# A change to a kernel

A Trainium2 kernel in raw Bass. Each change is traced through the code before it is run; then its result is given, and at the end why.

## The inputs

From the reference program:

~~~python
kernel_name = 'mk_conv_preact_d2_conv_nchw64_r2_4a0ae2'
~~~

The reference program's inputs, by name, type and shape:

~~~text
x: float32 [16, 32, 112, 112]
L1_conv_gn1_w: float32 [32]
L1_conv_gn1_b: float32 [32]
L1_conv_conv1_w: float32 [32, 33, 3, 3]
L1_conv_conv1_b: float32 [32]
L1_conv_gn2_w: float32 [32]
L1_conv_gn2_b: float32 [32]
L1_conv_conv2_w: float32 [32, 33, 3, 3]
L1_conv_conv2_b: float32 [32]
L1_conv_gn3_w: float32 [32]
L1_conv_gn3_b: float32 [32]
~~~

## The kernel

This version passes the check below. Parts that the changes do not touch are left out, as marked.

~~~python
from contextlib import ExitStack
import numpy as np
import concourse.bass as bass
from concourse import mybir
F32 = mybir.dt.float32
F16 = mybir.dt.float16
I32 = mybir.dt.int32
ALU = mybir.AluOpType
ACT = mybir.ActivationFunctionType
AX_X = mybir.AxisListType.X
RMAX = bass.bass_isa.ReduceOp.max
C = 32
H = 112
NA = H // 2
NB = NA + 1
PADA = NA + 2
PB = NB + 1
SLOTS = 2
STEPS = 6
DT = 1.0 / STEPS
EPS = 1e-5
BANKS = 5
TILES1 = [8] + [7] * 7
TILES2 = [8] * 7
PARTS_A = [14] * 4
PARTS_B = [14, 14, 14, 15]
NP = 4
CQ = C // 2
NBATCH = CQ // 4
PIECE = CQ * H * H // 128
Z1, Z2, Y, IZ, IY, X0 = range(6)
MID, FOUR, FIVE, LAST_MID, LAST = range(5)
STATS = {
    MID: [(Z1, 0), (Z1, 1), (X0, 0), (Z2, 0), (Y, 0), (Z2, 1), (Y, 1)],
    FOUR: [(Z1, 0), (Z1, 1), (Z2, 0), (Y, 0), (Z2, 1), (Y, 1), (IZ, 0)],
    FIVE: [(Z1, 0), (IZ, 1), (Z1, 1), (IY, 0), (Z2, 0), (IY, 1), (Z2, 1)],
    LAST_MID: [(Z1, 0), (Z1, 1), (Z2, 0), (Y, 0), (Z2, 1), (Y, 1)],
    LAST: [(Z1, 0), (Z1, 1), (Z2, 0), (Z2, 1)],
}
POSTS = {k: [e for e in v if e[0] != X0] for k, v in STATS.items()}
PRES = {MID: [(Z1, 0), (Z1, 1), (Z2, 0), (Z2, 1)],
        FOUR: [(Z1, 0), (Z1, 1), (Z2, 0), (IZ, 0), (Z2, 1)],
        FIVE: [(Z1, 0), (IZ, 1), (Z1, 1), (Z2, 0), (Z2, 1)],
        LAST_MID: [(Z1, 0), (Z1, 1), (Z2, 0), (Z2, 1)],
        LAST: [(Z1, 0), (Z1, 1), (Z2, 0), (Z2, 1)]}
START_PLAN = {(0, 1): (0,), (0, 2): (1,), (0, 5): (2,), (1, 2): (3,), (1, 4): (6,)}
NPOST = 4
NHALF_STEPS = 10
MEAN, E2, MS, ES, VAR, VE, RSTD, SC, BI = range(9)
G1, B1, G2, B2, G3, B3, CB1, CB2 = range(8)
LO_ROW = 32
def offsets(rows):
    return [sum(rows[:k]) for k in range(len(rows))]
def dct_matrix():
    k = np.arange(H)[:, None].astype(np.float64)
    m = np.arange(H)[None, :].astype(np.float64)
    d = np.cos(np.pi * (2.0 * m + 1.0) * k / (2.0 * H))
    scale = np.full((H, 1), np.sqrt(2.0 / H))
    scale[0, 0] = np.sqrt(1.0 / H)
    return (scale * d).astype(np.float32)
def constants():
    d = dct_matrix()
    dct = np.stack([d.T, d.T.reshape(H, NA, 2).transpose(0, 2, 1).reshape(H, H)], axis=1)
    p = np.arange(128)
    same = (p[:, None] % C == p[None, :] % C).astype(np.float32)
    mats = np.zeros((128, 3, 128), np.float32)
    mats[:, 0] = same / 4
    mats[:, 1] = same / (H * H)
    mats[:, 2] = 0.5 / H
    coef = np.zeros((128, 2, 4, 128), np.float32)
    for conv in range(2):
        for q in range(4):
            rx, ry = q // 2, q % 2
            top, left = (ry == 1, rx == 1) if conv == 0 else (ry == 0, rx == 0)
            for ky in range(3):
                for kx in range(3):
                    row = [0.0] * 8
                    if top and ky == 0:
                        row[0] = -1.0
                        row[1] = float(left and kx == 0)
                        row[2] = float(not left and kx == 2)
                    if not top and ky == 2:
                        row[3] = -1.0
                        row[4] = float(left and kx == 0)
                        row[5] = float(not left and kx == 2)
                    row[6] = -float(left and kx == 0)
                    row[7] = -float(not left and kx == 2)
                    coef[3 * ky + kx, conv, q, 0:8] = row
                    coef[3 * ky + kx, conv, q, LO_ROW:LO_ROW + 8] = row
    ind = np.zeros((128, RIM), np.float16)
    for n, at in ((NB, RIM1), (NA, RIM2)):
        for base in (0, LO_ROW):
            ind[base, at:at + n] = 1
            ind[base + 1, at] = 1
            ind[base + 2, at + n - 1] = 1
            ind[base + 3, at + n:at + 2 * n] = 1
            ind[base + 4, at + n] = 1
            ind[base + 5, at + 2 * n - 1] = 1
    for base in (0, LO_ROW):
        ind[base + 6, RIMC::2] = 1
        ind[base + 7, RIMC + 1::2] = 1
    return dct, mats, coef, ind
RIM1, RIM2, RIMC = 0, 2 * NB, 2 * NB + 2 * NA
RIM = RIMC + 16
def build(nc, x, wt, w0, par, dct_c, mats_c, coef_c, ind_c, x1d, yd, out):
    B = x.shape[0]
    GROUPS = B // SLOTS
    NHALF = 2 * B
    HALVES = 2 * SLOTS
    with ExitStack() as ctx:
        def sb(name, shape, dt=F32):
            return ctx.enter_context(nc.sbuf_tensor(name, shape, dt))
        def pb(name):
            return ctx.enter_context(nc.psum_tensor(name, [128, 512], F32))
        def sem(name):
            return ctx.enter_context(nc.semaphore(name))
        y = [sb(f"y{s}", [128, NA * NA]) for s in range(SLOTS)]
        z = [sb(f"z{s}", [128, (NB + 1) * NB]) for s in range(SLOTS)]
        ha = [sb(f"ha{s}", [128, 2, PADA * PADA], F16) for s in range(SLOTS)]
        hb = [sb(f"hb{s}", [128, 2, (NB + 1) * PB], F16) for s in range(SLOTS)]
        xa = [sb(f"xa{s}", [128, NA * NA]) for s in range(SLOTS)]
        bn = [sb(f"bnt{s}", [128, 10, 6]) for s in range(SLOTS)]
# ... lines 123 to 132 left out
        m0 = sb("m0", [H, 6, 2 * CQ])
        bn0b = sb("bn0b", [H, CQ, 6])
        m0b = sb("m0b", [H, 6, 2 * CQ])
        fin = sb("fin", [128, 3, PIECE])
        xsb = fin[:].rearrange("p a n -> p (a n)")[0:H, 0:CQ * H].rearrange("h (c w) -> h c w", c=CQ)
        xnb = fin[:].rearrange("p a n -> p (a n)")[0:H, CQ * H:2 * CQ * H].rearrange("h (c w) -> h c w", c=CQ)
        x1b = y[1][0:H, 0:CQ * H].rearrange("h (c r j) -> h c r j", c=CQ, r=2)
        FIRST, SECOND = (xs[:], xn[:], x1s[:], bn0[:], m0[:]), (xsb, xnb, x1b, bn0b[:], m0b[:])
        w1 = sb("w1", [128, 4, 2, 128], F16)
        w2 = sb("w2", [128, 4, 2, 128], F16)
        rim_w = sb("rim_w", [128, 2, STEPS, 128], F16)
        rim_i = sb("rim_i", [128, RIM], F16)
        cbias = sb("cbias", [128, 2, STEPS])
        dct = sb("dct", [H, 2, H])
        mats = sb("mats", [128, 3, 128])
        prm = sb("prm", [128, 8])
        gb = sb("gb", [128, 8])
        half = sb("half", [128, CQ])
        epsc = sb("epsc", [128, 2])
        last_shift = sb("last_shift", [128, SLOTS])
        bias_now = sb("bias_now", [128, 2])
        zero = sb("zero", [128, 1])
        ones = sb("ones", [128, 1])
        cps = [pb(f"cps{i}") for i in range(BANKS)]
        sps = pb("sps")
        tps = pb("tps")
        xps = pb("xps")
        setup_in = sem("setup_in")
        s_set = sem("s_set")
        s_max = sem("s_max")
        s_rimps = sem("s_rimps")
        set_done = sem("set_done")
        pool_set = sem("pool_set")
        tile_done = sem("tile_done")
        evac_done = sem("evac_done")
        bn_done = sem("bn_done")
        pre_done = sem("pre_done")
        stat_done = sem("stat_done")
        stat_read = sem("stat_read")
        post_done = sem("post_done")
        pow_done = sem("pow_done")
        r_done = sem("r_done")
        hi_done = sem("hi_done")
        lo_done = sem("lo_done")
        rim_zero = sem("rim_zero")
        sp_gate = sem("sp_gate")
        bias_set = sem("bias_set")
        dve_gate = sem("dve_gate")
        pool_gate = sem("pool_gate")
        pz = sem("pz")
        yup_done = sem("yup_done")
        sq_done = sem("sq_done")
        fin_done = sem("fin_done")
        y_out = [sem(f"y_out{s}") for s in range(SLOTS)]
        y_new = [sem(f"y_new{s}") for s in range(SLOTS)]
        xa_in = [sem(f"xa_in{s}") for s in range(SLOTS)]
        ibn_done = sem("ibn_done")
        y0_done = sem("y0_done")
        isq_done = sem("isq_done")
        shift_set = sem("shift_set")
        xs_in = sem("xs_in")
        xsb_in = sem("xsb_in")
        s_m0 = sem("s_m0")
        pow0 = sem("pow0")
        s_xn = sem("s_xn")
        s_xnb = sem("s_xnb")
        t_done = sem("t_done")
        ts_done = sem("ts_done")
        xp_done = sem("xp_done")
        x1_done = sem("x1_done")
        x1_out = sem("x1_out")
        x1b_out = sem("x1b_out")
        fin_in = sem("fin_in")
        add_done = sem("add_done")
        out_done = sem("out_done")
        x1_tail = sem("x1_tail")
        y_tail = [sem(f"y_tail{s}") for s in range(SLOTS)]
        add_tail = [sem(f"add_tail{s}") for s in range(SLOTS)]
        out_tail = sem("out_tail")
        def tiles_before(g, s):
            return 8 + 30 * (STEPS * g + s)
        def parts_before(g, s):
            return 2 * NP + 4 * NP * (STEPS * g + s)
        def events_before(table, first, g, s, kind):
            mid, four, five = (len(table[k]) for k in (MID, FOUR, FIVE))
            if kind in (LAST_MID, LAST):
                in_group = len(table[LAST_MID]) * s
            else:
                in_group = 4 * mid + four if kind == FIVE else mid * s
            return first + (4 * mid + four + five) * g + in_group
        def stats_before(g, s, kind):
            return events_before(STATS, HALVES + 2 * SLOTS, g, s, kind)
        def posts_before(g, s, kind):
            return events_before(POSTS, 2 * SLOTS, g, s, kind)
        def pres_before(g, s, kind):
            return events_before(PRES, SLOTS, g, s, kind)
        def first_place(n):
            return n - SLOTS
        def tail_sum(engine, slot, k):
            def piece(t, at=0):
                return t[:, at:at + PIECE]
            o = piece(z[slot], k * PIECE).rearrange("p (n j r) -> p n r j", j=NA, r=2)
            a = piece(xa[slot], k * PIECE).rearrange("p (n r j) -> p n r j", j=NA, r=2)
            b = tail_y(slot, k).rearrange("p (n r j) -> p n r j", j=NA, r=2)
            engine.tensor_tensor(o, a, b, ALU.add).then_inc(add_tail[slot], 1)
        def tail_y(slot, k):
            return fin[:, k, :] if slot == 0 else y[0][:, k * PIECE:(k + 1) * PIECE]
        x_half = x.rearrange("b (f c) h w -> (b f) h c w", f=2)
        x1_half = x1d.rearrange("b (f c) h r j -> (b f) h c (r j)", f=2)
# ... lines 242 to 244 left out
        def grid_a_in_dram(t, b, q):
            rx, ry = q // 2, q % 2
            v = t.rearrange("b c (i e) r j -> b e r c i j", e=2)
            if isinstance(b, int):
                return v[b, ry, rx]
            return v[bass.ds(b, 1), ry, rx].rearrange("b c i j -> (b c) i j")
        def col(t, slot, kind, k, n=1):
            return t[:, slot, kind, k:k + n]
        block = ctx.enter_context(nc.Block())
        @block.sync
        def _(sp):
            def setup_loads():
                for dst, src in ((prm, par), (mats, mats_c), (rim_i, ind_c)):
                    sp.dma_start(dst[:], src).then_inc(setup_in, 16)
                sp.dma_start(z[0][:, 0:2 * 9 * C], wt).then_inc(setup_in, 16)
                sp.dma_start(z[1][:, 0:256], w0).then_inc(setup_in, 16)
                sp.dma_start(z[1][:, 256:256 + 1024], coef_c).then_inc(setup_in, 16)
                sp.dma_start(dct[:], dct_c).then_inc(setup_in, 16)
            def load_half(index, n):
                sp.wait_ge(x1_done, NBATCH * n + 1)
                sp.dma_start(xs[:], x_half[bass.ds(index, 1)].rearrange("a h c w -> (a h) c w")).then_inc(xs_in, 16)
            def load_first(image, k):
                dst, arrived = ((xs[:], xs_in), (xsb, xsb_in))[k]
                sp.dma_start(dst, x_half[2 * image + k]).then_inc(arrived, 16)
            def store_first(image, k):
                src, left = ((x1s[:], x1_out), (x1b, x1b_out))[k]
                sp.dma_start(x1_half[2 * image + k], src.rearrange("h c r j -> h c (r j)")).then_inc(left, 16)
            def store_half(n):
                sp.wait_ge(x1_done, NBATCH * (n + 1) + 1)
                sp.dma_start(x1_half[bass.ds(n, 1)].rearrange("a h c w -> (a h) c w"),
                             x1s[:].rearrange("h c r j -> h c (r j)")).then_inc(x1_out, 16)
            def load_start(slot, b):
                for q in range(4):
                    sp.dma_start(xa[slot][q * C:(q + 1) * C, :].rearrange("c (i j) -> c i j", j=NA),
                                 grid_a_in_dram(x1d, b, q)).then_inc(xa_in[slot], 16)
            def new_state(slot, n):
                sp.wait_ge(y0_done, n)
                sp.dma_start(y[slot][:], xa[slot][:]).then_inc(y_new[slot], 16)
            def last_piece(g, n):
                at = bass.ds((n + NHALF - HALVES) % NHALF, 1)
                sp.wait_ge(out_done, 16 * n + 16)
                sp.sem_inc(sp_gate, 1)
                sp.wait_ge(isq_done, SLOTS * (g + 1) + 1)
                sp.dma_start(fin[:, 0, :], x1_piece[at].rearrange("a p n -> (a p) n")).then_inc(fin_in, 16)
                sp.dma_start(fin[:, 1, :], y_piece[at].rearrange("a p n -> (a p) n")).then_inc(fin_in, 16)
                sp.wait_ge(add_done, n + 2)
                sp.dma_start(out_piece[at].rearrange("a p n -> (a p) n"),
                             fin[:, 2, :]).then_inc(out_done, 16)
            sp.sem_inc(out_done, 16 * (HALVES + 1))
            sp.sem_inc(fin_in, 32 * HALVES)
            sp.sem_inc(x1_out, 16)
            load_first(0, 0)
            load_first(0, 1)
# ... lines 298 to 310 left out
            def store_state(g, slot):
                sp.wait_ge(fin_done, 2 * (SLOTS * g + slot + 1))
                for q in range(4):
                    sp.dma_start(grid_a_in_dram(yd, g * SLOTS + slot, q),
                                 y[slot][q * C:(q + 1) * C, :].rearrange("c (i j) -> c i j", j=NA)
                                 ).then_inc(y_out[slot], 16)
            LG = GROUPS - 1
            with sp.Fori(0, LG) as g:
# ... lines 319 to 326 left out
                for slot in range(SLOTS):
                    store_state(g, slot)
                    sp.wait_ge(y_out[slot], 64 * g + 64)
                    sp.sem_inc(sp_gate, 1)
                    new_state(slot, SLOTS * (g + 1) + slot + 1)
            with sp.Fori(0, HALVES) as s:
# ... lines 333 to 340 left out
            def state_back(slot):
                sp.wait_ge(y_out[slot], 64 * GROUPS)
                for k in range(2):
                    sp.dma_start(tail_y(slot, k), y_piece[LG * HALVES + 2 * slot + k]).then_inc(y_tail[slot], 16)
            def results(slot):
                for k in range(2):
                    sp.wait_ge(add_tail[slot], k + 1)
                    sp.dma_start(out_piece[LG * HALVES + 2 * slot + k], z[slot][:, k * PIECE:(k + 1) * PIECE]
                                 ).then_inc(out_tail, 16)
# ... lines 350 to 361 left out
        def _(pool):
            def rsqrt(slot, kind, n):
                pool.wait_ge(post_done, NPOST * n + 2)
                nc.gpsimd.tensor_tensor(col(small, slot, kind, RSTD), col(small, slot, kind, VE),
                                        half[:, 0:1], ALU.pow).then_inc(pow_done, 1)
            def zero_rim(slot, lo, rim, own):
                v = hb[slot][:].rearrange("p l (i j) -> p l i j", j=PB)
                for k, (r0, rows) in enumerate(zip(offsets(PARTS_B), PARTS_B)):
                    part, first, last = slice(r0, r0 + rows), slice(0, 1), slice(NB - 1, NB)
                    places = [(0, 64, part, first), (64, 128, part, last)]
                    if k == 0:
                        places += [(0, 32, first, slice(0, NB)), (64, 96, first, slice(0, NB))]
                    if k == NP - 1:
                        places += [(32, 64, last, slice(0, NB)), (96, 128, last, slice(0, NB))]
                    pool.wait_ge(lo_done, lo + k + 1)
                    pool.sem_inc(pool_gate, 1)
                    for m, (p0, p1, ri, rj) in enumerate(places):
                        ins = nc.gpsimd.memset(v[p0:p1, :, ri, rj], 0.0)
                        if m < len(places) - 1:
                            ins.then_inc(pz, 1)
                            own = own + 1
                            pool.wait_ge(pz, own)
                        else:
                            ins.then_inc(rim_zero, 1)
                            pool.wait_ge(rim_zero, rim + k + 1)
                        pool.sem_inc(pool_gate, 1)
            def per_channel(v):
                return v.rearrange("p (c o) -> p c o", o=1).broadcast_to([H, CQ, H])
            def half_rsqrt(n, m):
                pool.wait_ge(s_m0, NHALF_STEPS * (n + 1))
                nc.gpsimd.tensor_tensor(m[:, 4, 0:CQ], m[:, 3, CQ:2 * CQ], half[0:H, :], ALU.pow).then_inc(pow0, 1)
            def centre_half():
                nc.gpsimd.tensor_tensor(xn[:], xs[:], per_channel(m0[:, 2, 0:CQ]), ALU.subtract).then_inc(s_xn, 1)
            def scale_half(n):
                pool.wait_ge(s_xn, 2 * first_place(n) + 1)
                pool.wait_ge(pow0, n + 1)
                nc.gpsimd.tensor_tensor(xn[:], xn[:], per_channel(m0[:, 4, 0:CQ]), ALU.mult).then_inc(s_xn, 1)
            def last_add(n):
                pool.wait_ge(fin_in, 32 * n + 32)
                o = fin[:, 2, :].rearrange("p (n j r) -> p n r j", j=NA, r=2)
                a = fin[:, 0, :].rearrange("p (n r j) -> p n r j", j=NA, r=2)
                b = fin[:, 1, :].rearrange("p (n r j) -> p n r j", j=NA, r=2)
                nc.gpsimd.tensor_tensor(o, a, b, ALU.add).then_inc(add_done, 1)
            def setup():
                for slot in range(SLOTS):
                    pool.memset(z[slot][:, NB * NB:], 0.0).then_inc(pool_set, 1)
                    pool.memset(ha[slot][:], 0.0).then_inc(pool_set, 1)
                pool.wait_ge(s_max, 1)
                for conv in range(2):
                    nc.gpsimd.partition_all_reduce(epsc[:, conv:conv + 1], small[:, 0, conv, 0:1], 128, RMAX
                                                   ).then_inc(pool_set, 1)
            pool.memset(half[:], -0.5).then_inc(pool_set, 1)
            pool.wait_ge(pool_set, 1)
            pool.sem_inc(add_done, HALVES + 1)
            for image in range(SLOTS):
                half_rsqrt(2 * image, m0)
# ... lines 418 to 424 left out
            for slot in range(SLOTS):
                rsqrt(slot, IZ, 2 * slot)
                rsqrt(slot, IY, 2 * slot + 1)
            PZ = 8
            def step(g, s, kind):
                lo, rim = parts_before(g, s), 2 * NP * (STEPS * g + s)
                own = 2 * PZ * (STEPS * g + s)
                first = posts_before(g, s, kind)
                for n, (what, slot) in enumerate(POSTS[kind]):
                    rsqrt(slot, what, first + n)
                    if what == Z1:
                        zero_rim(slot, lo + NP * slot, rim + NP * slot, own + PZ * slot)
                    if kind == MID and (what, slot) == (Z2, 0):
                        half_rsqrt(HALVES * (g + 1) + s, m0)
                        centre_half()
                    if kind == MID and (what, slot) == (Y, 0):
                        scale_half(HALVES * (g + 1) + s)
                if kind == MID:
                    with pool.If(g > 0):
                        last_add(g * HALVES + s)
# ... lines 445 to 459 left out
        def _(act):
            def set_bias(conv, t, n):
                src = cbias[:, conv, t:t + 1] if isinstance(t, int) else cbias[:, conv, bass.ds(t, 1)]
                nc.scalar.activation(bias_now[:, conv:conv + 1], src, ACT.Identity).then_inc(bias_set, 1)
                act.wait_ge(bias_set, n + 1)
            def evacuate(slot, conv, k, i, n):
                rows = (TILES1, TILES2)[conv]
                width = (NB, NA)[conv]
                r0, r = offsets(rows)[k], rows[k]
                act.wait_ge(tile_done, n + i + 1)
                nc.scalar.activation(z[slot][:, r0 * width:(r0 + r) * width], cps[i % BANKS][:, 0:r * width],
                                     ACT.Identity, bias=bias_now[:, conv:conv + 1]).then_inc(evac_done, 1)
            def activate(slot, kind, k):
                if kind == Z1:
                    lo = offsets(PARTS_B)[k] * NB
                    n = PARTS_B[k] * NB
                else:
                    lo = offsets(PARTS_A)[k] * NA
                    n = PARTS_A[k] * NA
                src = {Z1: z, Y: y, IY: xa}[kind][slot]
                nc.scalar.activation(z[slot][:, lo:lo + n], src[:, lo:lo + n], ACT.Relu,
                                     bias=col(small, slot, kind, BI), scale=col(small, slot, kind, SC)
                                     ).then_inc(r_done, 1)
            def start_state(slot, n, post):
                act.wait_ge(post_done, post)
                nc.scalar.activation(xa[slot][:], xa[slot][:], ACT.Identity, bias=col(small, slot, IZ, BI),
                                     scale=col(small, slot, IZ, SC), accum_out=isum[:, slot, 0:1]
                                     ).then_inc(y0_done, 1)
            def start_squares(slot, n, adds=None):
                act.wait_ge(y0_done, n + 1)
                act.wait_ge(isq_done, n + 1)
                unread = z[1][:, 0:NA * NA]
                if adds is not None:
                    act.wait_ge(add_done, adds)
                    unread = fin[:, 0:2, :].rearrange("p a n -> p (a n)")
                nc.scalar.activation(unread, xa[slot][:], ACT.Square,
                                     accum_out=isum[:, slot, 1:2]).then_inc(isq_done, 1)
            def batch_copy(b, n):
                act.wait_ge(t_done, n + 1)
                nc.scalar.copy(ts[:, b % 2, :, :].rearrange("p c k -> p (c k)"), tps[0:H, 0:4 * H]
                               ).then_inc(ts_done, 1)
# ... lines 501 to 524 left out
                def posted(what, slot):
                    return NPOST * (posts_before(g, s, kind) + POSTS[kind].index((what, slot)) + 1)
                def final_state(slot, k):
                    act.wait_ge(yup_done, yup + NP * slot + 2 * k + 2)
                    act.wait_ge(post_done, posted(Z2, slot))
                    lo, m = k * NA * NA // 2, NA * NA // 2
                    nc.scalar.activation(y[slot][:, lo:lo + m], y[slot][:, lo:lo + m], ACT.Identity,
                                         bias=last_shift[:, slot:slot + 1]).then_inc(fin_done, 1)
# ... lines 533 to 592 left out
        def _(dve):
            chain = [0]
            def link(ins):
                chain[0] += 1
                ins.then_inc(s_set, 1)
                dve.wait_ge(s_set, chain[0])
            def go(ins):
                chain[0] += 1
                ins.then_inc(s_set, 1)
            def settled():
                dve.wait_ge(s_set, chain[0])
# ... lines 604 to 687 left out
            def finish_setup():
                for slot in range(SLOTS):
                    go(nc.vector.tensor_copy(shift[:, slot:slot + 1], gb[:, 5:6]))
                settled()
                nc.vector.tensor_copy(epsc[:], gb[:, 6:8]).then_inc(set_done, 1)
            def power_of_two(v, fl, inv):
                link(nc.vector.tensor_scalar(v, v, 1e-18, 1e18, ALU.max, ALU.min))
                link(nc.vector.tensor_scalar(fl.bitcast(I32), v.bitcast(I32), 0x7F800000, None, ALU.bitwise_and))
                link(nc.vector.tensor_scalar(inv.bitcast(I32), fl.bitcast(I32), -1.0, float(254 << 23),
                                             ALU.mult, ALU.add))
            def tile_stats(slot, conv, k, n):
                dve.wait_ge(evac_done, n + 1)
                if conv == 1:
                    r0, r = offsets(TILES2)[k], TILES2[k]
# ... lines 702 to 712 left out
                if k == 7:
                    nc.vector.bn_stats(bn[slot][0:32, 8, :], v[0:32, NB - 1, 1:NB])
                    nc.vector.bn_stats(bn[slot][64:96, 8, :], v[64:96, NB - 1, 0:NB - 1])
                    nc.vector.bn_stats(bn[slot][64:128, 9, :], v[64:128, 1:NB - 1, 0])
                    nc.vector.bn_stats(bn[slot][0:64, 9, :], v[0:64, 1:NB - 1, NB - 1]).then_inc(bn_done, 1)
            def pre(slot, kind, groups, n):
                src = (bni if kind == IZ else bn)[slot]
                dve.sem_inc(dve_gate, 1)
                nc.vector.bn_aggr(col(small, slot, kind, MEAN, 2), src[:, 0:groups, :].rearrange("p a b -> p (a b)")
                                  ).then_inc(pre_done, 1)
                dve.wait_ge(pre_done, 2 * n + 1)
                nc.vector.scalar_tensor_tensor(out=col(small, slot, kind, E2), in0=col(small, slot, kind, MEAN),
                                               scalar=col(small, slot, kind, MEAN), in1=col(small, slot, kind, E2),
                                               op0=ALU.mult, op1=ALU.add).then_inc(pre_done, 1)
            def post(slot, kind, ev, n, last=False, meanwhile=None):
                done = NPOST * n
                eps = {Z1: gb[:, 6:7], Z2: gb[:, 7:8]}.get(kind, EPS)
# ... lines 730 to 743 left out
                nc.vector.scalar_tensor_tensor(out=col(small, slot, kind, VAR), in0=col(small, slot, kind, MS),
                                               scalar=col(small, slot, kind, MS), in1=col(small, slot, kind, ES),
                                               op0=ALU.mult, op1=ALU.subtract, reverse1=True).then_inc(post_done, 1)
                dve.wait_ge(post_done, done + 1)
                nc.vector.tensor_scalar(col(small, slot, kind, VE), col(small, slot, kind, VAR), 0.0, eps,
# ... lines 749 to 755 left out
                nc.vector.scalar_tensor_tensor(out=bias, in0=col(small, slot, kind, MS),
                                               scalar=col(small, slot, kind, SC), in1=beta,
                                               op0=ALU.mult, op1=ALU.subtract, reverse1=True).then_inc(post_done, 1)
                if kind == Z2:
                    dve.wait_ge(post_done, done + NPOST)
            def split(slot, grid_b, k, n, halves=(0, 1)):
# ... lines 762 to 774 left out
                if 1 in halves:
                    dve.wait_ge(hi_done, n + k + 1)
                    nc.vector.tensor_tensor(v[:, 1], src, v[:, 0], ALU.subtract).then_inc(lo_done, 1)
            def euler(slot, k, last):
                lo, m = offsets(PARTS_A)[k] * NA, PARTS_A[k] * NA
                acc = {} if last else {"accum_out": ysum[:, slot, k, 0:1]}
                nc.vector.scalar_tensor_tensor(out=y[slot][:, lo:lo + m], in0=z[slot][:, lo:lo + m],
                                               scalar=col(small, slot, Z2, SC), in1=y[slot][:, lo:lo + m],
                                               op0=ALU.mult, op1=ALU.add, **acc).then_inc(yup_done, 1)
            def start_stats(slot, n, tiles):
                if tiles[0] == 0:
                    dve.wait_ge(xa_in[slot], 64 * n + 64)
                for k in tiles:
                    ins = nc.vector.bn_stats(bni[slot][:, k, :], xa[slot][:, k * 448:(k + 1) * 448])
                if tiles[-1] == 6:
                    ins.then_inc(ibn_done, 1)
            def half_stats(channels, buffers=FIRST):
                src, _, _, bn0, _ = buffers
                for c in channels:
                    ins = nc.vector.bn_stats(bn0[:, c, :], src[:, c, :])
                if channels[-1] == CQ - 1:
                    ins.then_inc(s_m0, 1)
# ... lines 797 to 824 left out
            def half_add(b, n, buffers=FIRST):
                dve.wait_ge(xp_done, n + 1)
                xs, _, x1s = buffers[:3]
                xv = xs[:, 4 * b:4 * b + 4, :].rearrange("p c (j r) -> p c r j", r=2)
                nc.vector.tensor_tensor(x1s[:, 4 * b:4 * b + 4], xps[0:H, 0:4 * H].rearrange(
                    "p (c r j) -> p c r j", c=4, r=2), xv, ALU.add).then_inc(x1_done, 1)
            dve.sem_inc(x1_done, 1)
            dve.sem_inc(stat_read, 1)
            go(nc.vector.memset(zero[:], 0.0))
            go(nc.vector.memset(ones[:], 1.0))
# ... lines 835 to 859 left out
            dve.wait_ge(ibn_done, 1)
            pre(0, IZ, 7, 0)
            post(0, IZ, HALVES, 0)
            finish_setup()
            post(0, IY, HALVES + 1, 1)
            for k in range(NP):
                split(0, False, k, 0)
            for k in range(8):
                tile_stats(0, 0, k, k)
                if k == 3:
                    start_stats(1, 0, range(7))
                    dve.wait_ge(ibn_done, 2)
                    pre(1, IZ, 7, 1)
                    post(1, IZ, HALVES + 2, 2)
            post(1, IY, HALVES + 3, 3)
            for k in range(NP - 1):
                split(1, False, k, NP)
            def step(g, s, kind):
                n = tiles_before(g, s) - 8
                parts = parts_before(g, s)
                bns = 1 + 4 * (STEPS * g + s)
                hn = HALVES * (g + 1) + s
                def pre_of(what, slot, groups):
                    pre(slot, what, groups, pres_before(g, s, kind) + PRES[kind].index((what, slot)))
                def post_of(what, slot, last=False, meanwhile=None):
                    post(slot, what, stats_before(g, s, kind) + STATS[kind].index((what, slot)),
                         posts_before(g, s, kind) + POSTS[kind].index((what, slot)), last, meanwhile)
                i = 8
                for phase, (slot, other, conv) in enumerate(((1, 0, 0), (0, 1, 1))):
                    dve.wait_ge(bn_done, bns + phase)
                    pre_of(Z1, other, 10)
                    for k in range(len((TILES1, TILES2)[conv])):
                        tile_stats(slot, conv, k, n + i)
                        i += 1
                        if k == 0:
                            if phase == 0:
                                post_of(Z1, other, meanwhile=lambda: split(1, False, 3, parts - NP, (0,)))
                                split(1, False, 3, parts - NP, (1,))
                            elif kind == MID:
                                post_of(Z1, other, meanwhile=lambda: half_stats(range(12, CQ)))
                            else:
                                post_of(Z1, other)
                        if 1 <= k <= 4:
                            split(other, True, k - 1, parts + NP * phase)
                        if kind == MID and phase == 0 and 2 <= k <= 7:
                            if k == 2:
# ... lines 906 to 913 left out
                        if kind == FIVE and phase == 0 and k == 1:
                            dve.wait_ge(ibn_done, SLOTS * (g + 1) + 2)
                            pre_of(IZ, 1, 7)
                        if kind == FIVE and phase == 0 and k == 7:
                            post_of(IZ, 1)
                        if kind == FIVE and phase == 1 and k == 5:
                            post_of(IY, 0)
                held, first = (2, (0, 1)) if kind == MID else (3, (0,))
                for phase, (slot, other, conv) in enumerate(((1, 0, 1), (0, 1, 0))):
                    dve.wait_ge(bn_done, bns + 2 + phase)
                    pre_of(Z2, other, 7)
                    if kind == LAST and phase == 1:
                        post_of(Z2, 1, True)
                        for part in range(NP):
                            euler(1, part, True)
                        break
                    state = parts + 2 * NP + NP * phase
                    for k in range(len((TILES1, TILES2)[conv])):
                        if kind == MID and phase == 1 and 3 <= k < 3 + NBATCH:
                            if k == 3:
# ... lines 934 to 937 left out
                        if k == 0:
                            post_of(Z2, other, kind in (FIVE, LAST),
                                    meanwhile=(lambda: split(0, False, held, state - NP, first)) if phase == 1 else
                                    (lambda: start_stats(0, g + 1, (4, 5))) if kind == FOUR else None)
                            if kind == FIVE:
                                nc.vector.tensor_copy(shift[:, other:other + 1], gb[:, 5:6]).then_inc(shift_set, 1)
                                dve.wait_ge(shift_set, SLOTS * g + phase + 1)
                            dve.wait_ge(y_new[other], 16 * (g + 1))
                        if phase == 1 and k == 2 and held == 2:
                            split(0, False, 3, state - NP)
                        if k == 0:
                            for part in range(NP):
                                euler(other, part, kind in (FIVE, LAST))
                                if phase == 1 and part == 1 and kind != MID:
                                    split(0, False, held, state - NP, (1,))
                        if kind == FOUR and phase == 0 and k == 4:
                            dve.wait_ge(ibn_done, SLOTS * (g + 1) + 1)
                            pre_of(IZ, 0, 7)
                        if kind in (MID, LAST_MID) and k == 3:
                            post_of(Y, other)
                        if kind == FOUR and k == 3:
                            part = ((6,), (4, 5))[phase]
                            post_of(Y, other, meanwhile=lambda: start_stats(phase, g + 1, part))
                        if kind == FIVE and phase == 0 and k == 4:
                            post_of(IY, 1)
                        if kind == FOUR and phase == 1 and k == 6:
                            post_of(IZ, 0, meanwhile=lambda: split(1, False, 2, state))
                        elif kind != LAST and 4 <= k <= (5 + phase if kind == MID else 6):
                            split(other, False, k - 4, state)
                        if kind == FOUR and (phase, k) in START_PLAN:
                            start_stats(1, g + 1, START_PLAN[phase, k])
            with dve.Fori(0, GROUPS - 1) as g:
# ... lines 970 to 972 left out
                step(g, 5, FIVE)
            with dve.Fori(0, STEPS - 1) as s:
                step(GROUPS - 1, s, LAST_MID)
            step(GROUPS - 1, 5, LAST)
# ... lines 977 to 981 left out
        def _(pe):
            def rim_tables():
                pe.wait_ge(setup_in, 16 * 7)
                coef = z[1][:, 256:1280].rearrange("p (v q r) -> p v q r", v=2, q=4)
                w0v = z[1][:, 0:256].rearrange("p (v n) -> p v n", v=2)
                pe.wait_ge(s_set, 2)
                for conv in range(2):
                    for q in range(4):
                        pe.matmul(cps[conv][:, q * C:(q + 1) * C], coef[:, conv, q, :],
                                  w0v[:, conv, q * C:(q + 1) * C], start=True, stop=True)
                    last = pe.matmul(cps[2 + conv][:, 0:1], w0v[:, conv, :], ones[:, 0:1], start=True, stop=True)
                last.then_inc(s_rimps, 1)
            def conv_tile(slot, conv, k, i, t, between):
                rows = (TILES1, TILES2)[conv]
                r0, r = offsets(rows)[k], rows[k]
                width = (NB, NA)[conv]
                pitch = (PADA, PB)[conv]
                w = (w1, w2)[conv]
                h = (ha, hb)[conv][slot][:].rearrange("p l (i j) -> p l i j", j=pitch)
                ps = cps[i % BANKS][:, 0:r * width].rearrange("p (i j) -> p i j", j=width)
                products = [(tap, wl, hl) for wl, hl in ((0, 0), (0, 1), (1, 0)) for tap in range(4)]
                def product(n):
                    tap, wl, hl = products[n]
                    a, b = tap // 2, tap % 2
                    return pe.matmul(ps, w[:, tap, wl, :], h[:, hl, r0 + a:r0 + a + r, b:b + width],
                                     start=(n == 0), stop=(n == len(products) - 1))
                for m in range(len(products) - 1):
                    if (k, m) in between:
                        between[k, m]()
                    product(m)
                rw = rim_w[:, conv, t, :] if isinstance(t, int) else \
                    rim_w[:, conv, bass.ds(t, 1), :].rearrange("p a n -> p (a n)")
                at = (RIM1, RIM2)[conv]
                if k == 0:
                    pe.matmul(ps[:, 0, :], rw, rim_i[:, at:at + width], start=False, stop=False)
                if k == len(rows) - 1:
                    pe.matmul(ps[:, r - 1, :], rw, rim_i[:, at + width:at + 2 * width], start=False, stop=False)
                pe.matmul(ps[:, :, 0:width:width - 1], rw,
                          rim_i[:, RIMC:RIMC + 2 * r].rearrange("p (i j) -> p i j", j=2),
                          start=False, stop=False)
                product(len(products) - 1).then_inc(tile_done, 1)
            def needs(conv, k):
                rows = (TILES1, TILES2)[conv]
                parts = (PARTS_A, PARTS_B)[conv]
                last = offsets(rows)[k] + rows[k] + (0 if conv == 0 else 1)
                last = min(last, sum(parts))
                return next(p + 1 for p in range(NP) if offsets(parts)[p] + parts[p] >= last)
            def tile(slot, conv, k, i, n, t, ready, base, between=()):
                if k == 0 or needs(conv, k) > needs(conv, k - 1):
                    pe.wait_ge(ready, base + needs(conv, k))
                if not (isinstance(n, int) and n + i < BANKS):
                    pe.wait_ge(evac_done, n + i - BANKS + 1)
                conv_tile(slot, conv, k, i, t, between)
            def statistics(slot, kind, ev, wait, value):
                pe.wait_ge(stat_read, ev + 1)
                pe.wait_ge(wait, value)
                if kind in (Z1, Z2, IZ):
                    last = pe.matmul(sps[:, 0:2], mats[:, 0, :], col(small, slot, kind, MEAN, 2),
                                     start=True, stop=True)
                elif kind == IY:
                    last = pe.matmul(sps[:, 0:2], mats[:, 1, :], isum[:, slot, :], start=True, stop=True)
                else:
                    last = pe.matmul(sps[:, 0:2 * NP], mats[:, 1, :],
                                     ysum[:, slot].rearrange("p k n -> p (k n)"), start=True, stop=True)
                last.then_inc(stat_done, 1)
            def half_mean(n, ev, m0=m0):
                pe.wait_ge(stat_read, ev + 1)
                pe.wait_ge(s_m0, NHALF_STEPS * n + 7)
                pe.matmul(sps[0:H, 0:2 * CQ], mats[0:H, 2, 0:H], m0[:, 0, :], start=True, stop=True
                          ).then_inc(stat_done, 1)
            def dct_rows(b, n, xn=xn):
                pe.wait_ge(ts_done, n + 1)
                for c in range(4):
                    last = pe.matmul(tps[0:H, c * H:(c + 1) * H], xn[:, 4 * b + c, :], dct[:, 0, :],
                                     start=True, stop=True)
                last.then_inc(t_done, 1)
            def dct_columns(b, n):
                pe.wait_ge(ts_done, n + 2)
                pe.wait_ge(x1_done, n + 1)
                for c in range(4):
                    last = pe.matmul(xps[0:H, c * H:(c + 1) * H], ts[:, b % 2, c, :], dct[:, 1, :],
                                     start=True, stop=True)
                last.then_inc(xp_done, 1)
            def rows_of(b, hn):
                if b == 0:
                    pe.wait_ge(s_xn, 2 * first_place(hn) + 2)
                dct_rows(b, NBATCH * hn + b)
            rim_tables()
            for image in range(SLOTS):
                half_mean(2 * image, 2 * image)
                half_mean(2 * image + 1, 2 * image + 1, m0b)
                for k, (ready, src) in enumerate(((s_xn, xn), (s_xnb, xnb))):
                    n = NBATCH * (2 * image + k)
                    pe.wait_ge(ready, 2 * image + 2)
                    dct_rows(0, n, src)
                    for b in range(NBATCH):
                        if b < NBATCH - 1:
                            dct_rows(b + 1, n + b + 1, src)
                        dct_columns(b, n + b)
            statistics(0, IZ, HALVES, pre_done, 2)
            statistics(0, IY, HALVES + 1, isq_done, 2)
            pe.wait_ge(set_done, 1)
            for k in range(8):
                tile(0, 0, k, k, 0, 0, lo_done, 0,
                     {(6, 0): lambda: statistics(1, IZ, HALVES + 2, pre_done, 4)})
            statistics(1, IY, HALVES + 3, isq_done, 3)
            def step(g, s, kind):
                n = tiles_before(g, s) - 8
                parts = parts_before(g, s)
                rim = 2 * NP * (STEPS * g + s)
                sq = 2 * NP * (5 * g + s)
                hn = HALVES * (g + 1) + s
                def statistics_of(what, slot):
                    if what in (Z1, Z2, IZ):
                        wait, value = pre_done, 2 * (pres_before(g, s, kind) + PRES[kind].index((what, slot)) + 1)
                    elif what == IY:
                        wait, value = isq_done, SLOTS * (g + 1) + slot + 2
                    else:
                        wait, value = sq_done, sq + NP * (slot + 1)
                    statistics(slot, what, stats_before(g, s, kind) + STATS[kind].index((what, slot)), wait, value)
                def among(*places):
                    return {(k, m): (lambda e=event: statistics_of(*e)) for k, m, event in places}
                i = 8
                between = among((2, {MID: 1, FOUR: 1, FIVE: 10}.get(kind, 6), (Z1, 0)))
                if kind == FIVE:
                    between.update(among((7, 0, (IZ, 1))))
                for k in range(8):
                    tile(1, 0, k, i, n, s, lo_done, parts - NP, between)
                    i += 1
                between = among((2, 0, (Z1, 1)) if kind == FIVE else (1, 9, (Z1, 1)))
                if kind == MID:
                    between[5, 6] = lambda: half_mean(hn, stats_before(g, s, kind) + STATS[MID].index((X0, 0)))
                if kind == FIVE:
                    between.update(among((5, 0, (IY, 0))))
                for k in range(7):
                    tile(0, 1, k, i, n, s, rim_zero, rim, between)
                    i += 1
                between = among((1, 9 if kind == FIVE else 3, (Z2, 0)))
                if kind not in (FIVE, LAST):
                    between.update(among((4, 9, (Y, 0))))
                elif kind == FIVE:
                    between.update(among((4, 0, (IY, 1))))
                for k in range(7):
                    tile(1, 1, k, i, n, s, rim_zero, rim + NP, between)
                    i += 1
                if kind == LAST:
                    statistics_of(Z2, 1)
                    return
                between = among((1, 3, (Z2, 1)) if kind == MID else (2, 0, (Z2, 1)))
                if kind != FIVE:
                    between.update(among((4, 2, (Y, 1)) if kind == MID else (5, 8, (Y, 1))))
                if kind == FOUR:
                    between.update(among((6, 3, (IZ, 0))))
                if kind == MID:
                    for b in range(NBATCH):
                        between[2 + b, 0] = lambda b=b: rows_of(b, hn)
                        between[3 + b, 9] = lambda b=b: dct_columns(b, NBATCH * hn + b)
                for k in range(8):
                    tile(0, 0, k, i, n, s + 1 if kind != FIVE else 0, lo_done, parts + 2 * NP, between)
                    i += 1
            with pe.Fori(0, GROUPS - 1) as g:
                with pe.Fori(0, HALVES) as s:
                    step(g, s, MID)
                step(g, 4, FOUR)
                step(g, 5, FIVE)
            with pe.Fori(0, STEPS - 1) as s:
                step(GROUPS - 1, s, LAST_MID)
            step(GROUPS - 1, 5, LAST)
def kernel(**inputs):
    import numpy as _np
    import concourse.bacc as _bacc
    from concourse import mybir as _mybir
    from concourse.bass_utils import run_bass_kernel_spmd as _run
    pre = "L1_conv_"
    x = _np.ascontiguousarray(inputs["x"])
    w = [_np.transpose(inputs[pre + f"conv{k}_w"], (1, 2, 3, 0)) for k in (1, 2)]
    wt = _np.concatenate([_np.tile(v[1:].reshape(C, 9 * C), (4, 1)) for v in w], axis=1)
    w0 = _np.zeros((128, 256), _np.float32)
    w0[0:9] = _np.concatenate([_np.tile(v[0].reshape(9, C), (1, 4)) for v in w], axis=1)
    par = _np.tile(_np.stack([inputs[pre + k] for k in (
        "gn1_w", "gn1_b", "gn2_w", "gn2_b", "gn3_w", "gn3_b", "conv1_b", "conv2_b")], axis=1), (4, 1))
    dct, mats, coef, ind = constants()
    arrays = {"x": x, "wt": wt, "w0": w0, "par": par, "dct": dct, "mats": mats,
              "coef": coef.reshape(128, 1024), "ind": ind}
    nc = _bacc.Bacc("TRN2", target_bir_lowering=False, num_devices=1)
    feed, aps = {}, []
    for name, a in arrays.items():
        a = _np.ascontiguousarray(a)
        feed[f"in_{name}_dram"] = a
        aps.append(nc.dram_tensor(f"in_{name}_dram", a.shape, _mybir.dt.from_np(a.dtype), kind="ExternalInput").ap())
    B = x.shape[0]
    x1d = nc.dram_tensor("x1_dram", (B, C, H, 2, NA), _mybir.dt.float32, kind="Internal").ap()
    yd = nc.dram_tensor("y_dram", (B, C, H, 2, NA), _mybir.dt.float32, kind="Internal").ap()
    out = nc.dram_tensor("out_0_dram", x.shape, _mybir.dt.float32, kind="ExternalOutput").ap()
    build(nc, *aps, x1d, yd, out)
    r = _run(nc, [feed], core_ids=[0])
    return r.results[0]["out_0_dram"]
~~~

## The check

Each version is built for the chip and then run in the instruction-level simulator with its race detector on. The run must end, and the outputs must be finite and agree with the reference within bounds. A version can fail by a data race, a semaphore race, a deadlock, NaN or inf, wrong values, a read of memory that it has not written, or a refusal by the build. The simulator fills memory that was never written with NaN and refuses most reads of bytes that still belong to an earlier tile.

## Change 1, to the kernel above

~~~diff
--- before.py
+++ after.py
@@ -175,6 +175,7 @@
         hi_done = sem("hi_done")
         lo_done = sem("lo_done")
         rim_zero = sem("rim_zero")
+        pe_gate = sem("pe_gate")
         sp_gate = sem("sp_gate")
         bias_set = sem("bias_set")
         dve_gate = sem("dve_gate")
@@ -1032,6 +1033,49 @@
                 if not (isinstance(n, int) and n + i < BANKS):
                     pe.wait_ge(evac_done, n + i - BANKS + 1)
                 conv_tile(slot, conv, k, i, t, between)
+            def quarter_pair(slot, k, i, n, t, ready, base, between=()):
+                first = needs(0, k - 1) if k else 0
+                if needs(0, k + 1) > first:
+                    pe.wait_ge(ready, base + needs(0, k + 1))
+                if not (isinstance(n, int) and n + i + 1 < BANKS):
+                    pe.wait_ge(evac_done, n + i + 1 - BANKS + 1)
+                pe.sem_inc(pe_gate, 1)
+                h = ha[slot][:].rearrange("p l (i j) -> p l i j", j=PADA)
+                rw = rim_w[:, 0, t, :] if isinstance(t, int) else \
+                    rim_w[:, 0, bass.ds(t, 1), :].rearrange("p a n -> p (a n)")
+                r0 = [offsets(TILES1)[k + d] for d in range(2)]
+                rows = [TILES1[k + d] for d in range(2)]
+                ps = [cps[(i + d) % BANKS][:, 0:rows[d] * NB].rearrange("p (i j) -> p i j", j=NB) for d in range(2)]
+                parts = [slice(0, 64), slice(64, 128)]
+                products = [(wl, hl) for wl, hl in ((0, 0), (0, 1), (1, 0))]
+                def quarter(d, ix, ox, n):
+                    taps = [(a, b) for a in range(2) for b in range(2) if 0 <= 2 * b + ix - ox < 3]
+                    wl, hl = products[n // len(taps)]
+                    a, b = taps[n % len(taps)]
+                    return pe.matmul(ps[d][parts[ox]], w1[parts[ix], 2 * a + b, wl, parts[ox]],
+                                     h[parts[ix], hl, r0[d] + a:r0[d] + a + rows[d], b:b + NB],
+                                     start=(ix == ox and n == 0 and d == 0) or (ix != ox and n == 0 and d == 1),
+                                     stop=False)
+                def rims(d):
+                    if k + d == 0:
+                        pe.matmul(ps[d][:, 0, :], rw, rim_i[:, RIM1:RIM1 + NB], start=False, stop=False)
+                    if k + d == len(TILES1) - 1:
+                        pe.matmul(ps[d][:, rows[d] - 1, :], rw, rim_i[:, RIM1 + NB:RIM1 + 2 * NB],
+                                  start=False, stop=False)
+                    return pe.matmul(ps[d][:, :, 0:NB:NB - 1], rw,
+                                     rim_i[:, RIMC:RIMC + 2 * rows[d]].rearrange("p (i j) -> p i j", j=2),
+                                     start=False, stop=True)
+                for d in range(2):
+                    for m in range(12):
+                        if (k + d, m) in between:
+                            between[k + d, m]()
+                        quarter(d, 0, 0, m)
+                        quarter(d, 1, 1, m)
+                        if m < 6:
+                            quarter(1 - d, 1, 0, m)
+                            quarter(1 - d, 0, 1, m)
+                rims(0).then_inc(tile_done, 1)
+                rims(1).then_inc(tile_done, 1)
             def statistics(slot, kind, ev, wait, value):
                 pe.wait_ge(stat_read, ev + 1)
                 pe.wait_ge(wait, value)
@@ -1081,9 +1125,9 @@
             statistics(0, IZ, HALVES, pre_done, 2)
             statistics(0, IY, HALVES + 1, isq_done, 2)
             pe.wait_ge(set_done, 1)
-            for k in range(8):
-                tile(0, 0, k, k, 0, 0, lo_done, 0,
-                     {(6, 0): lambda: statistics(1, IZ, HALVES + 2, pre_done, 4)})
+            for k in range(0, 8, 2):
+                quarter_pair(0, k, k, 0, 0, lo_done, 0,
+                             {(6, 0): lambda: statistics(1, IZ, HALVES + 2, pre_done, 4)})
             statistics(1, IY, HALVES + 3, isq_done, 3)
             def step(g, s, kind):
                 n = tiles_before(g, s) - 8
@@ -1105,9 +1149,9 @@
                 between = among((2, {MID: 1, FOUR: 1, FIVE: 10}.get(kind, 6), (Z1, 0)))
                 if kind == FIVE:
                     between.update(among((7, 0, (IZ, 1))))
-                for k in range(8):
-                    tile(1, 0, k, i, n, s, lo_done, parts - NP, between)
-                    i += 1
+                for k in range(0, 8, 2):
+                    quarter_pair(1, k, i, n, s, lo_done, parts - NP, between)
+                    i += 2
                 between = among((2, 0, (Z1, 1)) if kind == FIVE else (1, 9, (Z1, 1)))
                 if kind == MID:
                     between[5, 6] = lambda: half_mean(hn, stats_before(g, s, kind) + STATS[MID].index((X0, 0)))
@@ -1136,9 +1180,9 @@
                     for b in range(NBATCH):
                         between[2 + b, 0] = lambda b=b: rows_of(b, hn)
                         between[3 + b, 9] = lambda b=b: dct_columns(b, NBATCH * hn + b)
-                for k in range(8):
-                    tile(0, 0, k, i, n, s + 1 if kind != FIVE else 0, lo_done, parts + 2 * NP, between)
-                    i += 1
+                for k in range(0, 8, 2):
+                    quarter_pair(0, k, i, n, s + 1 if kind != FIVE else 0, lo_done, parts + 2 * NP, between)
+                    i += 2
             with pe.Fori(0, GROUPS - 1) as g:
                 with pe.Fori(0, HALVES) as s:
                     step(g, s, MID)
~~~

### Trace

1. Hunks in order.
- Hunk 1 adds the semaphore `pe_gate`.
- Hunk 2 adds `quarter_pair`. It computes two conv-0 tiles at once in `cps[i % BANKS]` and `cps[(i+1) % BANKS]` as 64×64 matmuls. It reads `w1`, `ha`, `rim_w` and `rim_i`, waits on `ready` and `evac_done`, and increments `pe_gate` once and `tile_done` twice.
- Hunk 3 runs the prologue's 8 tiles as 4 pairs.
- Hunk 4 does the same for slot 1, conv 0, in `step` (i = 8..15).
- Hunk 5 does the same for slot 0, conv 0 (i = 30..37). Its `between` holds `rows_of`, `dct_columns` and statistics.

2. `pe_gate`. `pe.sem_inc(pe_gate, 1)` is only incremented, once per pair, and no wait can be met by it. It runs on the sequencer between the waits and the first matmul. One semaphore more is small against the 256 on the core, of which some are reserved.

3. Operands. `parts = [slice(0, 64), slice(64, 128)]`. Both lhsT and rhs use `parts[ix]` and the output uses `parts[ox]`, so rows start at 0 or 64 and columns at 0 or 64. The Trainium skill, "TensorE: Matmul & The Clock Gate", requires the tile position to follow the operands' start partitions at 0/32/64/96, and it does here. The largest output is 8·57 = 456 columns, within 512. The rhs rows end at 50+1+7 = 58 = PADA, and the columns at 1+57 = 58. All are in bounds.

4. Taps. The condition is `0 <= 2*b + ix - ox < 3`.
- ix = ox: b = 0 gives 0 and b = 1 gives 2, so 4 taps × 3 products = 12, matching `range(12)`.
- ix=1, ox=0: b = 0 gives 1, b = 1 gives 3 and is dropped, so 2 taps and 6 matmuls.
- ix=0, ox=1: only b = 1 remains, again 6, matching `m < 6`.

The dropped blocks must be zero in `w1`. `place_weights` is left out, so this is not shown. The range matches a 3-wide kernel over parity rx = q // 2, which is the 64-partition half.

5. Start flags. In pass d = 0, m = 0, the issue order is:
- (tile0, ix0, ox0), start.
- (tile0, ix1, ox1), start.
- (tile1, ix1, ox0), start through `ix != ox and n == 0 and d == 1`.
- (tile1, ix0, ox1), start.

In pass 1, the calls (tile1, ix=ox) and (tile0, ix≠ox) all have start false. Each bank half gets exactly one start, on its first write. The Trainium skill, "PSUM — Partial Sum Buffer", states that a first matmul clears bits only in the quadrants it writes, so the ox1 start leaves ox0's bits alone. The statistics and DCT matmuls use `sps`, `tps` and `xps`, which are other banks. The rims add over all 128 partitions after both halves are set.

6. Row tiles in one bank. The same PSUM page warns that different row tiles writing one bank × quadrant at once collide and need software ordering. Call the pair's banks A and B.
- Pass 0: A partitions 0-63 come from row 0 only, A 64-127 from row 64, B 0-63 from row 64, B 64-127 from row 0. Each region has one row tile.
- Pass 1 swaps them: B 0-63 from row 0, B 64-127 from row 64, A 0-63 from row 64, A 64-127 from row 0.
- At the switch, the last pass-0 writes are (A, ix0, ox0, m=11) and (A, ix1, ox1, m=11). Next come two matmuls into B, then `quarter(0, 1, 0, 0)` into A 0-63 from row 64, and `quarter(0, 0, 1, 0)` into A 64-127 from row 0.
- No wait is printed between these; only `between[k+1, 0]`, where present, intervenes. At k = 0 in the prologue none is present.
- Matmuls start and finish in program order, but packed tiles overlap in time. The two B matmuls in between occupy array tiles (0,0) and (64,64), the same ones as the last A writes, so the array itself holds them back. That separation is plausible but it is not a semaphore.
- Even within one pass, rows 0 and 64 write bank A back to back in different quadrants. The page's measurements name bank × quadrant as the unit of collision, while AWS's wording says bank. This is a possible B.

7. Bank reuse. The wait is `evac_done >= n+i+1-BANKS+1`, the old wait for tile i+1, which also covers tile i. In the prologue, k=0 and k=2 skip it (1 and 3 < 5). k=4 waits for 1 (tile 5 uses bank 0), and k=6 waits for 3 (banks 1, 2). At i=8, n=0 the wait is 5, for banks 3 and 4, last held by tiles 3 and 4. Every write follows its evacuation.

8. `ready`. The tile ends, capped at 56 by `needs`, are 8, 15, 22, 29, 36, 43, 50 and 56, so `needs` = 1,2,2,3,3,4,4,4. Pair 0 waits for 2, pair 2 for 3, pair 4 for 4, and pair 6 waits for none. Can pair 4's earlier wait close a cycle? In phase (slot 0, conv 0), base is `parts + 2*NP`. DVE issues `split(0, False, held, ...)` at k=0 and the last part at k=0 (non-MID) or `k == 2` (MID), after `tile_stats` k ≤ 2. These need only tiles 30-32. For slot 1, part 3 is split at phase 0, k=0, after tile 8's evacuation, and pair 4 needs it later. Both close.

9. Delayed `tile_done`. Tile k is now signalled only after the pair's `between[k+1, ·]` waits. Each such wait must not depend on tile k's evacuation.
- Prologue: `(6,0)` needs `pre(1, IZ)` at DVE k=3, which is met.
- First phase: `(2, ·)` needs `pre_of(Z1)` from before tile 8. FIVE's `(7,0,(IZ,1))` needs `pre_of(IZ,1)` at k=1 and the earlier post, also met.
- FOUR: `(5,8,(Y,1))` needs `sq_done` from ACT.
- MID last phase, pair 2: pass 0 runs `rows_of(0)`, and pass 1 runs `between[3,0]` = `rows_of(1)`, which waits `ts_done` ≥ 4hn+2, i.e. ACT's `batch_copy` of batch 0. `between[3,9]` waits for the same value.

10. Does ACT reach that copy before tile 2 is signalled? In the old order PE signalled `t_done` inside tile 2, then `tile_done` for tile 2. ACT's placement of `batch_copy` is in lines 533 to 592, which are left out. If it stands after `evacuate` k=2, ACT waits for `tile_done` of tile 32 while PE waits for `ts_done` before `rims(0)`, which is a cycle. The diff leaves ACT unchanged.

11. DVE side of the same place. `3 <= k < 3 + NBATCH` places `half_add(b)` at k = 3+b. `dct_columns(1)` at `[4,9]` waits `x1_done` ≥ n+1, i.e. `half_add(0)` at DVE k=3, which needs tiles ≤ 32 and is met. `dct_columns(2)` at `[5,9]` sits in pair 4 and needs `half_add(1)` at DVE k=4. DVE reaches k=4 after k=3, and needs tile 34 only if `tile_stats` precedes `half_add` there. Lines 934-937 are left out; the printed `if` heads the loop body, ahead of where `tile_stats` falls, so `half_add(1)` needs tiles ≤ 33 only.

12. Weighing. Flags, bounds and bank waits close on printed lines. A deadlock depends on ACT's unseen order and cannot carry the verdict. What the printed lines do show is that every pair writes the same PSUM bank from row tiles 0 and 64 with no semaphore. This begins with the first two matmuls of the prologue's pair 0, with a same-quadrant swap at m=0 of pass 1. It comes before any MID step, so the forecast is a PSUM bank conflict, with a deadlock ranked second.

Verdict before the run: it fails with a data race (chance of passing: 30 in 100).

### Result

The version failed with a data race.

~~~text
PsumBankConflict: PSUM bank conflict (core 0): PE WRITE(cps1) and the earlier PE WRITE(cps1) both use PSUM bank 1, partitions 0-31, and nothing orders them: the earlier instruction is PE instruction #167 and engine PE is only synchronized with PE instructions through #144. PSUM collision: two Tensor Engine matmuls from different row tiles (stationary operands at SBUF partitions 64 and 0, tiling mode 64x64) write the same PSUM bank quadrant (partitions 0-63 and 0-63) without ordering. The PE array runs different row tiles of one tiling mode concurrently; on trn2 this is NRT error 1004 (PSUM_COLLISION) at 4 or more fp32 columns per matmul and silently wrong sums at 1-2 columns.
Prior Instruction I-5324 :  PE Matmult out=[dt.float32@cps1_set:[[512, 64], [1, 399]]] in=[dt.float16@ha0_set+431114:[[6728, 64], [58, 7], [1, 57]], dt.float16@w1_set+66176:[[1024, 64], [1, 64]]] start_tensor_calc=False stop_tensor_calc=False tile_size=(64, 64) tile_position=(64, 0) 
Current Instruction I-5338 :  PE Matmult out=[dt.float32@cps1_set:[[512, 64], [1, 399]]] in=[dt.float16@ha0_set+464:[[6728, 64], [58, 7], [1, 57]], dt.float16@w1_set:[[1024, 64], [1, 64]]] start_tensor_calc=False stop_tensor_calc=False tile_size=(64, 64) tile_position=(0, 0) 
~~~

## Trying a fix

Step 6 found it: the swap between passes. I-5324 is a pass-0 `quarter(1 - d, 1, 0, m)` into cps1; I-5338 is pass 1's `quarter(d, 0, 0, m)`. PE is synchronized only through #144, short of #167. Pass 1 must wait for pass 0's last matmul.

~~~diff
--- before.py
+++ after.py
@@ -177,4 +177,5 @@
         rim_zero = sem("rim_zero")
         pe_gate = sem("pe_gate")
+        swap_done = sem("swap_done")
         sp_gate = sem("sp_gate")
         bias_set = sem("bias_set")
@@ -1034,5 +1035,5 @@
                     pe.wait_ge(evac_done, n + i - BANKS + 1)
                 conv_tile(slot, conv, k, i, t, between)
-            def quarter_pair(slot, k, i, n, t, ready, base, between=()):
+            def quarter_pair(slot, k, i, n, t, ready, base, swaps, between=()):
                 first = needs(0, k - 1) if k else 0
                 if needs(0, k + 1) > first:
@@ -1067,9 +1068,13 @@
                                      start=False, stop=True)
                 for d in range(2):
+                    if d == 1:
+                        pe.wait_ge(swap_done, swaps + k // 2 + 1)
                     for m in range(12):
                         if (k + d, m) in between:
                             between[k + d, m]()
                         quarter(d, 0, 0, m)
-                        quarter(d, 1, 1, m)
+                        ins = quarter(d, 1, 1, m)
+                        if d == 0 and m == 11:
+                            ins.then_inc(swap_done, 1)
                         if m < 6:
                             quarter(1 - d, 1, 0, m)
@@ -1127,5 +1132,5 @@
             pe.wait_ge(set_done, 1)
             for k in range(0, 8, 2):
-                quarter_pair(0, k, k, 0, 0, lo_done, 0,
+                quarter_pair(0, k, k, 0, 0, lo_done, 0, 0,
                              {(6, 0): lambda: statistics(1, IZ, HALVES + 2, pre_done, 4)})
             statistics(1, IY, HALVES + 3, isq_done, 3)
@@ -1151,5 +1156,5 @@
                     between.update(among((7, 0, (IZ, 1))))
                 for k in range(0, 8, 2):
-                    quarter_pair(1, k, i, n, s, lo_done, parts - NP, between)
+                    quarter_pair(1, k, i, n, s, lo_done, parts - NP, rim + 4, between)
                     i += 2
                 between = among((2, 0, (Z1, 1)) if kind == FIVE else (1, 9, (Z1, 1)))
@@ -1182,5 +1187,5 @@
                         between[3 + b, 9] = lambda b=b: dct_columns(b, NBATCH * hn + b)
                 for k in range(0, 8, 2):
-                    quarter_pair(0, k, i, n, s + 1 if kind != FIVE else 0, lo_done, parts + 2 * NP, between)
+                    quarter_pair(0, k, i, n, s + 1 if kind != FIVE else 0, lo_done, parts + 2 * NP, rim + 8, between)
                     i += 2
             with pe.Fori(0, GROUPS - 1) as g:
~~~

Matmuls complete in order, so the increment on pass 0's last matmul covers both row tiles. Counts close: four pairs in the prologue, eight per step, and `rim` is 8 per step, giving bases 0, `rim + 4` and `rim + 8`. Each later increment follows the wait before it. The patch adds one semaphore. The chief risk is the deadlock of step 10, around `rows_of(1)` and the late `tile_done`; dropped taps and the partial `stop=True` weigh less. Chance of passing: 50 in 100.

The patched version passed the check.

The pass confirms that one wait at the pass switch satisfies the checker, that the bases 0, `rim + 4` and `rim + 8` close, and that the feared deadlock does not occur; the patched version was not run on a chip. The patch cures the fault. It orders slightly more than the hazard asks: pass 1's first two matmuls, into `cps1` in the prologue's pair 0, need only pass 0's cross writes, not its last matmul. All three call sites are mended. The count of eight pairs per step has one exception: the `LAST` step returns after four, and no later wait depends on the other four.

## Why change 1 failed

The rule is in the Trainium skill, "PSUM — Partial Sum Buffer": writes from different row tiles of one tiling mode into one bank × quadrant need ordering by software. Before the change, `conv_tile` gave every product 128-row operands, so each bank had one row tile and queue order was enough.

On a chip, an overlap gives error 1004 at this width. By the TensorE page named in step 3, matmuls finish in program order. Whether this pair really overlaps is not run; the `cps0` writes to one quadrant lie closer, with three matmuls between.

The trace in hindsight. Step 6 decided it by tabulating the row-tile swap between the passes. It followed the `cps0` pair in detail; the reported pair is the `cps1` swap, which comes two matmuls earlier.

Step 12 is false in "This begins with the first two matmuls of the prologue's pair 0". Those write partitions 0-63 and 64-127, different quadrants, and remain unordered in the patched version. The first conflict is at d=1, m=0.

Step 6's "the array itself holds them back" was a guess. Steps 4, 10 and 11 rested on left-out lines. The patched version keeps the taps, the `between` places and the delayed `tile_done`, so in the simulator the dropped blocks and the suspected deadlock do no harm.

To carry over. When matmuls from different row tiles of one tiling mode write one PSUM bank, list for each bank × quadrant every point where the writing row tile changes, whether or not the columns overlap. Check that each has an explicit PE drain between the two matmuls, or an increment on the earlier matmul, or on one issued after it, and a PE wait before the later one that rests on it, directly or through another engine, however many matmuls lie between.
